# A change to a kernel

A Trainium2 kernel in raw Bass for eight cores. Each change is traced through the code before it is run; then its result is given, and at the end why.

## The inputs

From the reference program:

~~~python
kernel_name = 'mk_sandwich_d1_jaxref_1024_6b09c0'
def setup_inputs(seed: int = 0):
    np.random.seed(seed)
    _w = jnp.asarray
    def _L0_attn_setup():
        import jax, jax.numpy as jnp
        import numpy as np
        import math
        DIM_EMB = 1024
        KSQRT = math.sqrt(DIM_EMB)
        key = jax.random.key(seed)
        ks = jax.random.split(key, 7)
        b, t, e, d = (4, 4096, DIM_EMB, 1024)
        s = 1.0 / math.sqrt(e)
        return {'x': jax.random.normal(ks[0], (b, t, e), dtype=jnp.float32), 'Wq': jax.random.normal(ks[1], (d, e), dtype=jnp.float32) * s, 'bq': jax.random.normal(ks[2], (d,), dtype=jnp.float32) * s, 'Wk': jax.random.normal(ks[3], (d, e), dtype=jnp.float32) * s, 'bk': jax.random.normal(ks[4], (d,), dtype=jnp.float32) * s, 'Wv': jax.random.normal(ks[5], (d, e), dtype=jnp.float32) * s, 'bv': jax.random.normal(ks[6], (d,), dtype=jnp.float32) * s}
    _L0_attn_in = _L0_attn_setup()
    def _L0_ffn_setup():
        import jax, jax.numpy as jnp
        import numpy as np
        QB = 127.0
        EPS = 1e-05
        def _ste(x, q):
            return x + jax.lax.stop_gradient(q - x)
        def bitlinear(x, W, b):
            w_scale = jnp.clip(jnp.mean(jnp.abs(W)), EPS, None)
            Wq = _ste(W, jnp.clip(jnp.round(W / w_scale), -1.0, 1.0) * w_scale)
            x_scale = jnp.clip(jnp.max(jnp.abs(x), axis=-1, keepdims=True), EPS, None)
            xq = _ste(x, jnp.clip(jnp.round(x * (QB / x_scale)), -QB - 1.0, QB) * (x_scale / QB))
            return jnp.einsum('bnd,hd->bnh', xq, Wq) + b
        key = jax.random.key(seed)
        k0, k1, k2 = jax.random.split(key, 3)
        B, N, D = (8, 4096, 1024)
        H = int(D * 4.0)
        x = jax.random.normal(k0, (B, N, D), dtype=jnp.float32)
        W1 = jax.random.normal(k1, (H, D), dtype=jnp.float32) * 0.02
        b1 = jnp.zeros((H,), dtype=jnp.float32)
        W2 = jax.random.normal(k2, (D, H), dtype=jnp.float32) * 0.02
        b2 = jnp.zeros((D,), dtype=jnp.float32)
        return {'x': x, 'W1': W1, 'b1': b1, 'W2': W2, 'b2': b2}
    _L0_ffn_in = _L0_ffn_setup()
    _d = {
        "L0_attn_x": _L0_attn_in["x"],
        "L0_attn_Wq": _L0_attn_in["Wq"],
        "L0_attn_bq": _L0_attn_in["bq"],
        "L0_attn_Wk": _L0_attn_in["Wk"],
        "L0_attn_bk": _L0_attn_in["bk"],
        "L0_attn_Wv": _L0_attn_in["Wv"],
        "L0_attn_bv": _L0_attn_in["bv"],
        "L0_ffn_W1": _L0_ffn_in["W1"],
        "L0_ffn_b1": _L0_ffn_in["b1"],
        "L0_ffn_W2": _L0_ffn_in["W2"],
        "L0_ffn_b2": _L0_ffn_in["b2"],
    }
    _x0 = _d["L0_attn_x"]
    _d["L0_attn_x"] = jax.random.normal(jax.random.fold_in(jax.random.key(seed), 1), (1, 16384, 1024), dtype=_x0.dtype)
    del _x0
    return _d
~~~

## The kernel

This version passes the check below. Parts that the changes do not touch are left out, as marked.

~~~python
import numpy as np
from contextlib import ExitStack
import concourse.bass as bass
import concourse.mybir as mybir
from concourse.bass_utils import run_bass_kernel_spmd
F32 = mybir.dt.float32
F16 = mybir.dt.float16
BF16 = mybir.dt.bfloat16
F8 = mybir.dt.float8e4
AF = mybir.ActivationFunctionType
ALU = mybir.AluOpType
AX = mybir.AxisListType.X
P = 128
E = 1024
H = 4096
S_TOT = 16384
NCORES = 8
QOWN = S_TOT // NCORES
EC = E // P
HC = H // P
NT_OWN = QOWN // P
NT_ALL = S_TOT // P
NB = 2 * (S_TOT // E)
NU = 4 * NB
EPS = 1e-5
QB = 127.0
ROUND = 1536.0
KIB = 1024
A11, A12, A21, A22, S1, S2, S4 = 0, 4, 8, 12, 16, 20, 24
S3 = A21
LO, HI, T1, T2, T3 = 0, 8, 16, 20, 24
VRING = 20
FIRST_ABS, FIRST_TERN = 70, 97
def pieces(first, u):
    k = u - first
    if k < 0:
        return range(0)
    return range(min(64, k * 5 // 2), min(64, (k + 1) * 5 // 2))
def own(n):
    return 8 * (n // 8) + (n % 8) // 2 + 4 * (n % 2)
def build_program():
    nc = bass.Bass("TRN2", target_bir_lowering=False)
    x_in = nc.dram_tensor("x_in", [S_TOT, E], F32, kind="ExternalInput").ap()
    wq_in = nc.dram_tensor("wq_in", [E, E], F32, kind="ExternalInput").ap()
    wk_in = nc.dram_tensor("wk_in", [E, E], F32, kind="ExternalInput").ap()
    wvt = nc.dram_tensor("wvt", [E, E], F32, kind="ExternalInput").ap()
    w1t = nc.dram_tensor("w1t", [E, H], F32, kind="ExternalInput").ap()
    w2t = nc.dram_tensor("w2t", [H, E], F32, kind="ExternalInput").ap()
    bq_in = nc.dram_tensor("bq_in", [E], F32, kind="ExternalInput").ap()
    bk_in = nc.dram_tensor("bk_in", [E], F32, kind="ExternalInput").ap()
    bv_in = nc.dram_tensor("bv_in", [E], F32, kind="ExternalInput").ap()
    b1_in = nc.dram_tensor("b1_in", [H], F32, kind="ExternalInput").ap()
    b2_in = nc.dram_tensor("b2_in", [E], F32, kind="ExternalInput").ap()
    y_out = nc.dram_tensor("y_out", [QOWN, E], F32, kind="ExternalOutput").ap()
    xn_scr = nc.dram_tensor("xn_scr", [NT_ALL, P, E], F16, kind="Internal").ap()
    k_scr = nc.dram_tensor("k_scr", [64, P, 28, P], F16, kind="Internal").ap()
    gq_scr = nc.dram_tensor("gq_scr", [P, 4, 16, P], F16, kind="Internal").ap()
    zn_scr = nc.dram_tensor("zn_scr", [NT_OWN, P, E], F16, kind="Internal").ap()
    w1_scr = nc.dram_tensor("w1_scr", [EC, P, H], F8, kind="Internal").ap()
    w2_scr = nc.dram_tensor("w2_scr", [HC, P, E], F8, kind="Internal").ap()
    with ExitStack() as ctx:
        probe = nc.alloc_sbuf_tensor("base_probe", [P, 8], F32)
        SB_BASE = None
        for a_ in nc.m.functions[0].allocations:
            try:
                if a_.memorylocations[0].name == "base_probe":
                    SB_BASE = int(a_.memorylocations[0].addr)
# ... lines 68 to 70 left out
        SB_LIMIT = SB_BASE + 212832
        cursor = [(SB_BASE + 64 + 63) // 64 * 64]
        def region(nbytes):
            off = cursor[0]
            cursor[0] = off + (nbytes + 31) // 32 * 32
            assert cursor[0] <= SB_LIMIT, (cursor[0], SB_LIMIT)
            return off
        def at(name, shape, dtype, off):
            return nc.alloc_sbuf_tensor_at(name, list(shape), dtype,
                                           offset=off).ap()
        R_K = [0, 0]
        R_K[0] = region(28 * KIB)
        R_G = region(4 * KIB)
        R_X = region(16 * KIB)
        R_K[1] = region(28 * KIB)
        R_Q = region(28 * KIB)
        R_Z = region(32 * KIB)
        R_V = region(40 * KIB)
        R_C = region(8 * KIB)
        R_U = region(6 * KIB)
        R_P = region(4 * KIB)
        R_PT = region(4 * KIB)
        R_N = region(2 * KIB)
        kb = [at(f"kb{i}", [P, 4, 28, P], F16, R_K[i]) for i in range(2)]
        xst = [at(f"xst{i}", [P, 2, E], F32, R_X + 8 * KIB * i)
               for i in range(2)]
        xst += [at(f"xst{i + 2}", [P, 2, E], F32, R_K[1] + 8 * KIB * i)
                for i in range(2)]
        qa = at("qa", [P, 4, 28, P], F16, R_Q)
        z_acc = at("z_acc", [P, 8, E], F32, R_Z)
        vb = at("vb", [P, VRING, E], F16, R_V)
        cb = [at(f"cb{i}", [P, E], F32, R_C + 4 * KIB * i) for i in range(2)]
        p1s = at("p1s", [P, 512], F32, R_U)
        u2 = at("u2", [P, 512], F32, R_U + 2 * KIB)
        wb = at("wb", [P, 512], F32, R_U + 4 * KIB)
        pb = [at(f"pb{i}", [P, E], F16, R_P + 2 * KIB * i) for i in range(2)]
        pt = [at(f"pt{i}", [P, EC, P], F16, R_PT + 2 * KIB * i)
              for i in range(2)]
        wst = [at(f"wst{i}", [P, E], F32, R_X + (4 + 4 * i) * KIB)
               for i in range(3)]
        w16 = [at(f"w16{i}", [P, E], F16, o) for i, o in enumerate(
            (R_G, R_G + 2 * KIB, R_V + 38 * KIB))]
        w8 = [at(f"w8{i}", [P, E], F8, R_V + (32 + i) * KIB) for i in range(2)]
        zn = [[at(f"zn0{i}", [P, E], F16, R_X + 2 * KIB * i)
               for i in range(2)],
              [at("zn10", [P, E], F16, R_V + 38 * KIB),
               at("zn11", [P, E], F16, R_N)]]
        wq_f = at("wq_f", [P, EC, E], F32, R_K[1] + 16 * KIB)
        wk_f = [at(f"wk_f{i}", [P, 2, E], F32, o) for i, o in enumerate(
            (R_Q + 20 * KIB, R_K[0] + 16 * KIB, R_P, R_V + 24 * KIB))]
        wq_b = at("wq_b", [P, EC, E], BF16, R_Z)
        wk_b = at("wk_b", [P, EC, E], BF16, R_Z + 16 * KIB)
        m_lo = at("m_lo", [P, 4, E], BF16, R_V + 32 * KIB)
# ... lines 124 to 141 left out
        b2 = at("b2", [P, E], F32, R_V + 24 * KIB)
        xr = [at("xr0", [P, E], F32, R_U), at("xr1", [P, E], F32, R_V + 28 * KIB)]
        zt = [at("zt0", [P, EC, P], F16, R_U + 4 * KIB),
              at("zt1", [P, EC, P], F16, R_V + 36 * KIB)]
        xq = [at(f"xq{i}", [P, E], F16, R_P + 2 * KIB * i) for i in range(2)]
        xqt = [at(f"xqt{i}", [P, EC, P], F16, R_PT + 2 * KIB * i)
               for i in range(2)]
        hf = at("hf", [P, H], F32, R_Z)
        hq = at("hq", [P, H], F16, R_Z + 16 * KIB)
        hqt = at("hqt", [P, HC, P], F16, R_Z + 24 * KIB)
        def cols(name, shape):
            n = int(np.prod(shape))
            return at(name, [P] + list(shape), F32, region(4 * n))
        ones_f = cols("ones_f", [P])
        mhalf = cols("mhalf", [2])
        half = cols("half", [1])
        minus1 = cols("minus1", [2])
        c_round = cols("c_round", [1])
        c_unround = cols("c_unround", [1])
        ident = at("ident", [P, P], F16, region(2 * P))
        bqc = cols("bqc", [EC])
        bqb = at("bqb", [P, EC], BF16, region(2 * EC))
        bcol = cols("bcol", [EC])
        bqs = cols("bqs", [EC])
        bsq = cols("bsq", [EC])
        fsq = cols("fsq", [16])
        ftot = cols("ftot", [2])
# ... lines 169 to 205 left out
        s2 = cols("s2", [4])
        ps_a = ExitStack()
        X = [ps_a.enter_context(nc.psum_tensor(f"X{i}", [P, 512], F32))
             for i in range(4)]
        Z = [ps_a.enter_context(nc.psum_tensor(f"Z{i}", [P, 512], F32))
             for i in range(3)]
        tb = ps_a.enter_context(nc.psum_tensor("tb", [P, EC, P], F16))
        ps_a.close()
        ps_b = ExitStack()
        mb = [ps_b.enter_context(nc.psum_tensor(f"mb{i}", [P, 512], F32))
              for i in range(8)]
        ps_b.close()
        ps_c = ExitStack()
        gb = [ps_c.enter_context(nc.psum_tensor(f"gb{i}", [P, 512], F32))
              for i in range(4)]
        ts = [ps_c.enter_context(nc.psum_tensor(f"ts{i}", [P, EC, P], F16))
              for i in range(4)]
        ps_c.close()
        ps_d = ExitStack()
        pj = ps_d.enter_context(nc.psum_tensor("pj", [P, E], F32))
        dn = ps_d.enter_context(nc.psum_tensor("dn", [P, E], F32))
        up = [ps_d.enter_context(nc.psum_tensor(f"up{i}", [P, 512], F32))
              for i in range(3)]
        ps_d.close()
        def sem(name):
            return ctx.enter_context(nc.semaphore(name))
        g_self = sem("g_self")
        g_bq = sem("g_bq")
        g_id = sem("g_id")
        bqc_ld = sem("bqc_ld")
        wq_ld = [sem(f"wq_ld{i}") for i in range(4)]
# ... lines 237 to 250 left out
        kc_d = sem("kc_d")
        kc_a = sem("kc_a")
# ... lines 253 to 280 left out
        t_mm = sem("t_mm")
        a_tb = sem("a_tb")
# ... lines 283 to 325 left out
        def prod(u, k):
            return 7 * u + (1, 6, 5, 7, 2, 3, 4).index(k) + 1
        def landed(n, ring):
            return 16 * (n // ring + 1)
        def w_src(w):
            if w < 32:
                c, q = w // 4, w % 4
                return w1t[c * P:(c + 1) * P, q * E:(q + 1) * E]
            return w2t[(w - 32) * P:(w - 31) * P, :]
        def w_dst(w):
            if w < 32:
                c, q = w // 4, w % 4
                return w1_scr[c][:, q * E:(q + 1) * E]
            return w2_scr[w - 32]
        x_t = x_in.rearrange("(t p) e -> t p e", p=P)
        def rescaled(u):
            return max(0, u - 3) if u < 64 else 60 + max(0, u - 67)
        def vslot(bb, kt):
            if bb < 16:
                return (2 * (4 * bb + kt % 4) + kt // 4) % VRING
            return 8 * ((bb + 1) % 2) + kt
        def x_buf(p):
            if p in (2, 3):
                return p, 16
            return p % 2, 16 if p < 2 else 16 * (p // 2)
        order = []
        for u in range(NU):
# ... lines 353 to 358 left out
        for t in range(NT_OWN + 1):
# ... lines 360 to 362 left out
                order += [("x", t + 1)]
            if t + 3 < NT_OWN:
                order += [("z", t + 3)]
        turn = {what: n for n, what in enumerate(order)}
        def pair(p):
            return 8 * (p // 4 % 16) + p % 4, 8 * (p // 4 % 16) + p % 4 + 4
        def m_rows(e_):
            return m_lo[:, e_, :] if e_ < 4 else m_hi[:, e_ - 4, :]
        with nc.Block() as block:
            @block.gpsimd
            def _(g):
                g.memset(ones_f[:], 1.0).then_inc(g_self, 1)
                g.memset(mhalf[:], -0.5).then_inc(g_self, 1)
                g.memset(half[:], 0.5).then_inc(g_self, 1)
                g.memset(minus1[:], -1.0).then_inc(g_self, 1)
                g.memset(c_round[:], ROUND).then_inc(g_self, 1)
                g.memset(c_unround[:], -ROUND).then_inc(g_self, 1)
                g.memset(ident[:], 0.0).then_inc(g_id, 1)
                for c in range(EC):
                    g.dma_start(out=bqc[:, c:c + 1],
                                in_=bq_in[c * P:(c + 1) * P].rearrange(
                                    "(p o) -> p o", o=1)).then_inc(bqc_ld, 16)
                g.wait_ge(g_self, 6)
                g.wait_ge(bqc_ld, 16 * EC)
                g.tensor_scalar(out=bqb[:], in0=bqc[:], scalar1=1.0,
                                scalar2=0.0, op0=ALU.mult, op1=ALU.add
                                ).then_inc(g_bq, 1)
                g.wait_ge(g_id, 1)
                g.affine_select(out=ident[:], in_=ident[:],
                                compare_op=ALU.not_equal, fill=1.0, base=0,
                                pattern=[[-1, P]], channel_multiplier=1
                                ).then_inc(g_id, 1)
                n_g = [6]
                def done(ins):
                    ins.then_inc(g_self, 1)
                    n_g[0] += 1
                    g.wait_ge(g_self, n_g[0])
# ... lines 400 to 435 left out
                def key_sums(p):
                    k = kb[p // 4 % 2][:, p % 4]
                    if p < 8:
                        g.wait_ge(kc_d, p + 1)
                        g.wait_ge(kc_a, p + 1)
                    else:
                        g.wait_ge(a_tb, turn["k", p, 1] + 1)
                    g.tensor_tensor(out=k[:, T1:T1 + 4, :],
                                    in0=k[:, HI:HI + 4, :],
# ... lines 445 to 453 left out
                def last_key_sum(p):
                    k = kb[p // 4 % 2][:, p % 4]
                    g.tensor_tensor(out=k[:, HI:HI + 4, :],
                                    in0=k[:, LO + 4:LO + 8, :],
                                    in1=k[:, T2:T2 + 4, :], op=ALU.subtract
                                    ).then_inc(t_ok, 1)
# ... lines 460 to 479 left out
                def weight_load(n):
                    if n < 3:
                        g.wait_ge(a_xs, NT_ALL)
                    elif n < 67:
                        g.wait_ge(a_ab, n - 2)
                    else:
                        g.wait_ge(a_rw, n - 66)
                    g.dma_start(out=wst[n % 3][:], in_=w_src(n % 64)
                                ).then_inc(wl_ld[n % 3], 16)
# ... lines 489 to 512 left out
                def max_step(u):
                    bb, pr = u // 4, u % 4
                    if bb % 16 == 0:
                        return
                    g.wait_ge(d_nb, u + 1)
                    if rescaled(u) > 1:
                        g.wait_ge(a_al, rescaled(u) - 1)
                    g.tensor_tensor(out=dnb[:], in0=nbm[:, bb % 2, pr, :],
                                    in1=nbm[:, (bb + 1) % 2, pr, :],
                                    op=ALU.subtract).then_inc(g_dn, 1)
# ... lines 523 to 587 left out
                def add_x(t):
                    g.wait_ge(a_n2, t + 1)
                    g.wait_ge(xr_ld[t % 2], landed(t, 2))
                    if t >= 5:
                        g.wait_ge(y_st[t % 5], landed(t - 5, 5))
                    g.tensor_tensor(out=x2[t % 5][:], in0=zb[t % 2][:],
                                    in1=xr[t % 2][:], op=ALU.add
                                    ).then_inc(g_x2, 1)
                def add_y(t):
                    g.wait_ge(a_on, t + 1)
                    g.tensor_tensor(out=x2[t % 5][:], in0=ob[t % 2][:],
                                    in1=x2[t % 5][:], op=ALU.add
                                    ).then_inc(g_y, 1)
# ... lines 601 to 617 left out
            def _(s):
                def load_x(p):
                    i, _ = x_buf(p)
                    if p in (4, 5):
                        s.wait_ge(a_xs, 2 * (p - 4) + 2)
                    elif p > 5:
                        s.wait_ge(a_xs, 2 * (p - 2) + 2)
                    t = pair(p)[0]
                    s.dma_start(
                        out=xst[i][:],
                        in_=x_t[t:t + 5:4].rearrange("t p e -> p t e")
                    ).then_inc(x_ld[i], 16)
                def store_xn(p):
                    lo, t = 2 * p % VRING, pair(p)[0]
                    s.wait_ge(a_xs, 2 * p + 2)
                    s.dma_start(
                        out=xn_scr[t:t + 5:4].rearrange("t p e -> p t e"),
                        in_=vb[:, lo:lo + 2, :]).then_inc(xn_st[p % 4], 16)
                def store_k(p):
                    s.wait_ge(t_ok, p + 1)
                    s.dma_start(out=k_scr[p], in_=kb[p // 4 % 2][:, p % 4]
                                ).then_inc(k_st[p % 8], 16)
                def load_k(p):
                    bb = p // 4
                    s.wait_ge(k_st[p % 8], 16 * ((p - 64) // 8 + 1))
                    s.wait_ge(prod_mm, prod(4 * bb - 5, 4))
                    s.dma_start(out=kb[bb % 2][:, p % 4], in_=k_scr[p - 64]
                                ).then_inc(k_ld[bb % 2], 16)
                def load_v(bb):
                    b = bb - 16
                    for i in range(4):
                        s.wait_ge(xn_st[i], 16 * (b + 1))
                    s.wait_ge(pv, 16 * (bb - 1))
                    for h in range(2):
                        t0 = 8 * b + 4 * h
                        s.dma_start(
                            out=vb[:, vslot(bb, 4 * h):vslot(bb, 4 * h) + 4, :],
                            in_=xn_scr[t0:t0 + 4].rearrange("t p e -> p t e")
                        ).then_inc(v_ld[bb % 2], 16)
                def store_q(n):
                    if n % 2 == 0:
                        s.wait_ge(gt_d, n // 2 + 1)
                    else:
                        s.wait_ge(gt_a, n // 2 + 1)
                    s.dma_start(out=gq_scr[:, :, n % 16, :],
                                in_=gst[:, n % 8]
                                ).then_inc(gq_st[n % 8], 16)
                def store_zn(u, i):
                    k = 4 * (u // 64) + u % 4
                    s.wait_ge(d_zn[i], k + 1)
                    s.dma_start(out=zn_scr[2 * k + i], in_=zn[u // 64][i][:]
                                ).then_inc(zn_st[i], 16)
                def load_zl(t):
                    s.wait_ge(zn_st[t % 2], 16 * (t // 2 + 1))
                    if t >= 2:
                        s.wait_ge(t_mm, turn["z", t - 2] + 1)
                    else:
                        s.wait_ge(pv, 4 * 124)
                    s.dma_start(out=zl[t % 2][:], in_=zn_scr[t]
                                ).then_inc(zl_ld[t % 2], 16)
# ... lines 678 to 759 left out
                def load_xr(t):
                    s.wait_ge(g_x2, t - 1)
                    s.dma_start(out=xr[t % 2][:],
                                in_=x_t[own(t)]
                                ).then_inc(xr_ld[t % 2], 16)
                def store_y(t):
                    s.wait_ge(g_y, t + 1)
                    s.dma_start(out=y_out[own(t) * P:(own(t) + 1) * P, :],
                                in_=x2[t % 5][:]).then_inc(y_st[t % 5], 16)
# ... lines 769 to 785 left out
            def _(pe):
                for h in range(2):
                    cs = slice(h * 512, h * 512 + 512)
                    for d in range(EC):
                        if h == 0:
                            pe.wait_ge(wq_ct, d + 1)
                        pe.wait_ge(wk_ct, EC * h + d + 1)
                        for e_ in range(EC):
                            if h == 1 and d == 0 and e_ % 2 == 0:
                                pe.wait_ge(m_cpd, e_ // 2 + 1)
                            if h == 1 and d == 0 and e_ % 2 == 1:
                                pe.wait_ge(m_cpa, e_ // 2 + 1)
                            mm = pe.matmul(mb[e_][:],
                                           wq_b[:, d, e_ * P:(e_ + 1) * P],
                                           wk_b[:, d, cs], start=(d == 0),
                                           stop=(d == EC - 1))
                            if d == EC - 1:
                                mm.then_inc(m_mm, 1)
                pe.wait_ge(g_bq, 1)
                pe.wait_ge(m_cpa, 6)
                for c in range(EC):
                    for d in range(EC):
                        mm = pe.matmul(gb[3][:, c:c + 1],
                                       wk_b[:, d, c * P:(c + 1) * P],
                                       bqb[:, d:d + 1], start=(d == 0),
                                       stop=(d == EC - 1))
                mm.then_inc(bq_mm, 1)
                def own_keys(n):
                    lo = 2 * (n // 2) + n % 2
                    pe.wait_ge(a_xs, n + 1)
                    if n >= 4 and n % 2 == 0:
                        pe.wait_ge(kc_d, n // 2 - 1)
                    elif n >= 4:
                        pe.wait_ge(kc_a, n // 2 - 1)
                    for c in range(EC):
                        mm = pe.transpose(ts[n % 4][:, c, :],
                                          vb[:, lo, c * P:(c + 1) * P],
                                          ident[:])
                    mm.then_inc(t0_mm, 1)
                def query_rows(n):
                    b, i, c = n // 16, n // 8 % 2, n % 8
                    if n >= 4 and n % 2 == 0:
                        pe.wait_ge(gt_d, n // 2 - 1)
                    elif n >= 4:
                        pe.wait_ge(gt_a, n // 2 - 1)
                    if n % 16 == 0:
                        pe.wait_ge(kc_d, 4 * b + 4)
                        pe.wait_ge(kc_a, 4 * b + 4)
                    for e_ in range(EC):
                        mm = pe.matmul(gb[n % 4][:],
                                       m_rows(e_)[:, c * P:(c + 1) * P],
                                       kb[b][:, :, 8 * i + e_, :],
                                       start=(e_ == 0), stop=(e_ == EC - 1))
                    mm.then_inc(gt_mm, 1)
                pe.wait_ge(g_id, 2)
                pe.wait_ge(m_cpd, 8)
                pe.wait_ge(m_cpa, 8)
                for n in range(4):
                    own_keys(n)
                pe.wait_ge(d_ft, 1)
                pe.matmul(gb[2][:, 0:2], ones_f[:], ftot[:], start=True,
# ... lines 847 to 854 left out
                for n in range(16, 32):
                    query_rows(n)
                def product(bank, q, a, k, first, last):
                    for c in range(4):
                        mm = pe.matmul(bank[:], q[:, a + c, :], k[:, :, c, :],
                                       start=(first and c == 0),
                                       stop=(last and c == 3),
                                       skip_group_check=not first)
                    return mm
                def turn_tile(what, tile):
                    pe.wait_ge(a_tb, turn[what])
                    for c in range(EC):
                        mm = pe.transpose(tb[:, c, :],
                                          tile[:, c * P:(c + 1) * P],
                                          ident[:])
                    mm.then_inc(t_mm, 1)
                def turn_p(u, i):
                    pe.wait_ge(a_p[i], u + 1)
                    turn_tile(("p", u, i), pb[i])
                def turn_k(p, i):
                    pe.wait_ge(a_xs, 2 * p + i + 1)
                    turn_tile(("k", p, i), vb[:, 2 * p % VRING + i])
                def turn_z(t):
                    pe.wait_ge(zl_ld[t % 2], landed(t, 2))
                    turn_tile(("z", t), zl[t % 2])
                def scores(u):
                    bb, pr = u // 4, u % 4
                    q, k = qa[:, pr], kb[bb % 2]
                    if bb % 16 == 0:
                        pe.wait_ge(qs_ok, 4 * (bb // 16) + pr + 1)
# ... lines 885 to 891 left out
                    if u:
                        pe.wait_ge(a_c11, u)
                    product(X[0], q, A11, k[:, :, LO:LO + 4], True,
                            True).then_inc(prod_mm, 1)
                    if u:
# ... lines 897 to 921 left out
                def values(u, i, h):
                    bb, pr = u // 4, u % 4
                    n = 4 * u + 2 * i + h
                    pe.wait_ge(a_tb, turn["p", u, i] + 1)
                    if n >= 3:
                        pe.wait_ge(d_z, n - 2)
# ... lines 928 to 930 left out
                    for kt in range(EC):
                        mm = pe.matmul(Z[n % 3][:], pt[i][:, kt, :],
                                       vb[:, vslot(bb, kt), cs],
                                       start=(kt == 0), stop=(kt == EC - 1))
                    mm.then_inc(pv, 1)
                for u in range(NU):
                    scores(u)
# ... lines 938 to 958 left out
                def project(t):
                    bank = dn if t == 1 else pj
                    pe.wait_ge(a_tb, turn["z", t] + 1)
                    if t == 0:
                        pe.wait_ge(wv_ld, 16 * EC)
# ... lines 964 to 970 left out
                    for h in range(2):
                        cs = slice(h * 512, h * 512 + 512)
                        for e_ in range(EC):
                            mm = pe.matmul(bank[:, cs], zt[t % 2][:, e_, :],
                                           wv[:, e_, cs], start=(e_ == 0),
                                           stop=(e_ == EC - 1))
                    mm.then_inc(pj_mm, 1)
                def turn_x(t):
                    pe.wait_ge(a_xq, t + 1)
                    turn_tile(("x", t), xq[t % 2])
                def ff_up(t):
                    pe.wait_ge(a_tb, turn["x", t] + 1)
                    if t == 0:
                        pe.wait_ge(w1_ld, 16 * EC)
                    for j in range(8):
# ... lines 986 to 990 left out
                        for e_ in range(EC):
                            mm = pe.matmul(up[n % 3][:], xqt[t % 2][:, e_, :],
                                           w1[:, e_, j * 512:(j + 1) * 512],
                                           start=(e_ == 0),
                                           stop=(e_ == EC - 1))
                        mm.then_inc(up_mm, 1)
                        if t and j % 2 == 1:
                            k = j // 2
# ... lines 999 to 1001 left out
                def ff_down(t, k):
# ... lines 1003 to 1005 left out
                    elif k == 0:
                        pe.wait_ge(d_o, t)
                    pe.wait_ge(a_tb, turn["h", t, k] + 1)
                    for c in range(8 * k, 8 * k + 8):
                        for h in range(2):
                            cs = slice(h * 512, h * 512 + 512)
                            mm = pe.matmul(dn[:, cs], hqt[:, c, :],
                                           w2[:, c, cs], start=(c == 0),
                                           stop=(c == HC - 1))
                    mm.then_inc(dn_ck, 1)
                project(0)
                turn_p(NU - 1, 0)
# ... lines 1018 to 1043 left out
            def _(v):
                n_v = [0]
                def done(ins):
                    ins.then_inc(d_self, 1)
                    n_v[0] += 1
                    v.wait_ge(d_self, n_v[0])
# ... lines 1050 to 1062 left out
                def ln_pair(lp):
                    ln_tile(lp, 0)
                    ln_tile(lp, 1)
                def m_evict(h):
                    cs = slice(h * 512, h * 512 + 512)
                    for e_ in range(0, EC, 2):
                        v.wait_ge(m_mm, EC * h + e_ + 1)
                        v.tensor_copy(out=m_rows(e_)[:, cs], in_=mb[e_][:]
                                      ).then_inc(m_cpd, 1)
                def m_squares(h):
                    cs = slice(h * 512, h * 512 + 512)
                    for e_ in range(0, EC, 2):
                        k = 2 * e_ + h
                        v.wait_ge(m_cpd, 4 * h + e_ // 2 + 1)
                        done(v.scalar_tensor_tensor(
                            out=sq_d[:], in0=m_rows(e_)[:, cs], scalar=1.0,
                            in1=m_rows(e_)[:, cs], op0=ALU.mult, op1=ALU.mult,
                            accum_out=fsq[:, k:k + 1]))
                def cast_q(d):
                    v.wait_ge(wq_ld[d // 2], 16)
                    v.tensor_copy(out=wq_b[:, d, :], in_=wq_f[:, d, :]
                                  ).then_inc(wq_ct, 1)
                def own_keys(n):
                    v.wait_ge(t0_mm, n + 1)
                    v.tensor_copy(out=kb[n // 8][:, n // 2 % 4, LO:LO + 8, :],
                                  in_=ts[n % 4][:]).then_inc(kc_d, 1)
                def query_rows(n):
                    i, c = n // 8 % 2, n % 8
                    v.wait_ge(gt_mm, n + 1)
                    if n == 0:
                        v.wait_ge(g_sc, 1)
                    if n >= 24:
                        v.wait_ge(gq_st[n % 8], 16)
                    v.tensor_scalar(
                        out=qa[:, :, 8 * i + c, :] if n < 16 else gst[:, n % 8],
                        in0=gb[n % 4][:].rearrange("p (r t) -> p r t", r=4),
                        scalar1=gsc[:], scalar2=bqs[:, c:c + 1], op0=ALU.mult,
                        op1=ALU.add).then_inc(gt_d, 1)
# ... lines 1101 to 1221 left out
                def weight_scales():
                    v.wait_ge(ws_mm, 1)
                    v.tensor_scalar(out=wsc[:], in0=X[2][:, 0:2],
                                    scalar1=1.0 / (H * E), scalar2=EPS,
                                    op0=ALU.mult, op1=ALU.max
                                    ).then_inc(ws_cp, 1)
                    v.wait_ge(ws_cp, 1)
                    v.reciprocal(out=winv[:], in_=wsc[:])
                    v.tensor_scalar(out=dq[:], in0=wsc[:], scalar1=1.0 / QB,
                                    scalar2=None, op0=ALU.mult
                                    ).then_inc(ws_ok, 1)
                def clip(w):
                    v.wait_ge(a_rw, w + 1)
                    v.tensor_scalar(out=w16[w % 3][:], in0=w16[w % 3][:],
                                    scalar1=ROUND - 1.0, scalar2=ROUND + 1.0,
                                    op0=ALU.max, op1=ALU.min
                                    ).then_inc(d_cl, 1)
# ... lines 1239 to 1262 left out
                def stats(k, src):
                    v.bn_stats(out=f_st[:, k, 0, :], in_=src[:, 0:512])
                    done(v.bn_stats(out=f_st[:, k, 1, :],
                                    in_=src[:, 512:1024]))
                    v.bn_aggr(out=f_mv[:, k, :], in_=f_st[:, k, :, :]
                              ).then_inc(d_f[k], 1)
                def add_bv(t):
                    v.wait_ge(pj_mm, t + 1)
                    if t == 0:
                        v.wait_ge(bb_ld, 32)
                        for i in range(2):
                            v.wait_ge(a_p[i], NU)
                    if t >= 2:
                        v.wait_ge(a_xq, t - 1)
                    v.tensor_tensor(out=zb[t % 2][:],
                                    in0=dn[:] if t == 1 else pj[:], in1=bv[:],
                                    op=ALU.add).then_inc(d_a, 1)
                def stats_b(t):
                    v.wait_ge(d_a, t + 1)
                    if t:
                        v.wait_ge(a_n2, t)
                    stats(0, zb[t % 2])
                def stats_c(t):
                    v.wait_ge(g_x2, t + 1)
                    if t:
                        v.wait_ge(a_x3, t)
                    stats(1, x2[t % 5])
# ... lines 1290 to 1317 left out
                def h_max(t, k):
                    v.wait_ge(a_ge, 4 * t + k + 1)
                    v.reduce_max(out=hmx[:, k:k + 1],
                                 in_=hf[:, k * E:(k + 1) * E], axis=AX,
                                 apply_absolute_value=True).then_inc(d_am, 1)
                def quant_h(t):
                    c, c4 = slice(t % 2, t % 2 + 1), slice(t % 4, t % 4 + 1)
                    v.wait_ge(d_am, 4 * t + 4)
                    done(v.reduce_max(out=hm[:, c], in_=hmx[:], axis=AX))
                    done(v.tensor_scalar_max(out=hm[:, c], in0=hm[:, c],
                                              scalar1=EPS))
                    v.tensor_tensor(out=s2[:, c4], in0=hm[:, c],
                                    in1=dq[:, 1:2], op=ALU.mult)
                    done(v.reciprocal(out=hinv[:, c], in_=hm[:, c]))
                    v.tensor_scalar(out=hinv[:, c], in0=hinv[:, c], scalar1=QB,
                                    scalar2=None, op0=ALU.mult
                                    ).then_inc(d_cm, 1)
# ... lines 1335 to 1385 left out
            def _(a):
                def cast_k(h, d):
                    cs = slice(h * 512, h * 512 + 512)
                    a.wait_ge(wk_ld[h][d // 2], 16)
                    a.copy(out=wk_b[:, d, cs], in_=wk_f[d // 2][:, d % 2, cs]
                           ).then_inc(wk_ct, 1)
                def m_evict(h):
                    cs = slice(h * 512, h * 512 + 512)
                    for e_ in range(1, EC, 2):
                        a.wait_ge(m_mm, EC * h + e_ + 1)
                        a.copy(out=m_rows(e_)[:, cs], in_=mb[e_][:]
                               ).then_inc(m_cpa, 1)
                def m_squares(h):
                    cs = slice(h * 512, h * 512 + 512)
                    for e_ in range(1, EC, 2):
                        k = 2 * e_ + h
                        a.wait_ge(m_cpa, 4 * h + e_ // 2 + 1)
                        if 4 * h + e_ // 2:
                            a.wait_ge(a_sq, 4 * h + e_ // 2)
                        a.activation(out=sq_a[:, 0:512], in_=m_rows(e_)[:, cs],
                                     func=AF.Square,
                                     accum_out=fsq[:, k:k + 1]
                                     ).then_inc(a_sq, 1)
                def normalise(p):
                    r, lo = p % 2, 2 * p % VRING
                    b, _ = x_buf(p)
                    a.wait_ge(g_ln, p + 1)
# ... lines 1413 to 1416 left out
                    for i in range(2):
                        a.activation(out=vb[:, lo + i, :], in_=xst[b][:, i, :],
                                     func=AF.Identity,
                                     bias=lnb[:, r, i:i + 1],
                                     scale=rstd[:, r, i:i + 1]
                                     ).then_inc(a_xs, 1)
                def own_keys(n):
                    a.wait_ge(t0_mm, n + 1)
                    a.copy(out=kb[n // 8][:, n // 2 % 4, HI:HI + 8, :],
                           in_=ts[n % 4][:]).then_inc(kc_a, 1)
                def query_rows(n):
                    i, c = n // 8 % 2, n % 8
                    a.wait_ge(gt_mm, n + 1)
                    if n == 1:
                        a.wait_ge(g_sc, 1)
                        a.wait_ge(bq_cp, 2)
                    if n >= 24:
                        a.wait_ge(gq_st[n % 8], 16)
                    a.activation(
                        out=qa[:, :, 8 * i + c, :] if n < 16 else gst[:, n % 8],
                        in_=gb[n % 4][:].rearrange("p (r t) -> p r t", r=4),
                        func=AF.Identity, scale=gsc[:], bias=bqs[:, c:c + 1]
                    ).then_inc(gt_a, 1)
# ... lines 1440 to 1463 left out
                def turned_p(u, i):
                    a.wait_ge(t_mm, turn["p", u, i] + 1)
                    if u:
                        a.wait_ge(pv, 4 * u - 2 + 2 * i)
                    else:
                        for n in range(4 * i, 4 * i + 4):
                            a.wait_ge(gq_st[n], 32)
                    a.copy(out=pt[i][:], in_=tb[:]).then_inc(a_tb, 1)
                def turned_k(p, i):
                    bb = p // 4
                    a.wait_ge(t_mm, turn["k", p, i] + 1)
                    a.wait_ge(prod_mm, prod(4 * bb - 5, 4))
                    a.wait_ge(k_st[p % 8], 16 * (p // 8))
                    a.copy(out=kb[bb % 2][:, p % 4, 8 * i:8 * i + 8, :],
                           in_=tb[:]).then_inc(a_tb, 1)
                def turned_z(t):
                    a.wait_ge(t_mm, turn["z", t] + 1)
                    if t == 0:
                        a.wait_ge(d_c12, NU)
                        a.wait_ge(d_c22, NU)
                    if t >= 2:
                        a.wait_ge(pj_mm, t - 1)
                    a.copy(out=zt[t % 2][:], in_=tb[:]).then_inc(a_tb, 1)
                def turned_x(t):
                    a.wait_ge(t_mm, turn["x", t] + 1)
                    if t >= 2:
                        a.wait_ge(up_mm, 8 * (t - 1))
                    else:
                        a.wait_ge(pv, 4 * NU)
                    a.activation(out=xqt[t % 2][:], in_=tb[:],
                                 func=AF.Identity, bias=c_unround[:]
                                 ).then_inc(a_tb, 1)
                def turned_h(t, k):
                    a.wait_ge(t_mm, turn["h", t, k] + 1)
                    if t:
                        a.wait_ge(dn_ck, 4 * (t - 1) + k + 1)
                    a.activation(out=hqt[:, 8 * k:8 * k + 8, :], in_=tb[:],
                                 func=AF.Identity, bias=c_unround[:]
                                 ).then_inc(a_tb, 1)
                def rescale(u):
                    if u // 4 % 16 == 0:
                        return
                    a.wait_ge(g_dn, rescaled(u))
                    a.activation(out=alpha[:, u % 4, :], in_=dnb[:],
                                 func=AF.Exp).then_inc(a_al, 1)
                def weight_abs(w):
                    a.wait_ge(wl_ld[w % 3], landed(w, 3))
                    a.activation(out=wst[w % 3][:], in_=wst[w % 3][:],
                                 func=AF.Abs, accum_out=asum[:, w:w + 1]
                                 ).then_inc(a_ab, 1)
                def weight_round(w):
                    n, o = 64 + w, w // 32
                    a.wait_ge(wl_ld[n % 3], landed(n, 3))
                    if w == 0:
                        a.wait_ge(ws_ok, 1)
                    if w >= 3:
                        a.wait_ge(a_w8, w - 2)
                    a.activation(out=w16[w % 3][:], in_=wst[n % 3][:],
                                 func=AF.Identity, bias=c_round[:],
                                 scale=winv[:, o:o + 1]).then_inc(a_rw, 1)
                def weight_fp8(w):
                    a.wait_ge(d_cl, w + 1)
                    if w >= 2:
                        a.wait_ge(w8_st[w % 2], 16 * (w // 2))
                    a.activation(out=w8[w % 2][:], in_=w16[w % 3][:],
                                 func=AF.Identity, bias=c_unround[:], saturate=False
                                 ).then_inc(a_w8, 1)
                for u in range(NU):
                    bb, pr = u // 4, u % 4
                    a.wait_ge(prod_mm, prod(u, 1))
                    if u:
                        a.wait_ge(d_u2, u)
                    a.copy(out=p1s[:], in_=X[0][:]).then_inc(a_p1, 1)
                    if u:
                        turned_p(u - 1, 0)
# ... lines 1539 to 1558 left out
                    for i in range(2):
                        if u:
                            a.wait_ge(t_mm, turn["p", u - 1, i] + 1)
                        else:
                            for n in range(8):
# ... lines 1564 to 1574 left out
                def norm_b(t):
                    a.wait_ge(g_f[0], t + 1)
                    a.activation(out=zb[t % 2][:], in_=zb[t % 2][:],
                                 func=AF.Identity, bias=f_nb[:, 0:1],
                                 scale=f_rs[:, 0:1]).then_inc(a_n2, 1)
                def norm_c(t):
                    a.wait_ge(g_f[1], t + 1)
                    a.activation(out=zb[t % 2][:], in_=x2[t % 5][:],
                                 func=AF.Identity, bias=f_nb[:, 1:2],
                                 scale=f_rs[:, 1:2]).then_inc(a_x3, 1)
                def norm_o(t):
                    a.wait_ge(g_f[2], t + 1)
                    a.activation(out=ob[t % 2][:], in_=ob[t % 2][:],
                                 func=AF.Identity, bias=f_nb[:, 2:3],
                                 scale=f_rs[:, 2:3]).then_inc(a_on, 1)
                def round_x(t):
                    a.wait_ge(d_d, t + 1)
                    if t == 0:
                        for i in range(2):
                            a.wait_ge(t_mm, turn["p", NU - 1, i] + 1)
                    if t >= 2:
                        a.wait_ge(t_mm, turn["x", t - 2] + 1)
                    a.activation(out=xq[t % 2][:], in_=zb[t % 2][:],
                                 func=AF.Identity, bias=c_round[:],
                                 scale=xinv[:, t % 2:t % 2 + 1]
                                 ).then_inc(a_xq, 1)
                def gelu(t, k):
                    a.wait_ge(d_hb, 8 * t + 2 * k + 2)
                    a.activation(out=hf[:, k * E:(k + 1) * E],
                                 in_=hf[:, k * E:(k + 1) * E], func=AF.Gelu
                                 ).then_inc(a_ge, 1)
                def round_h(t, k):
                    if k == 0:
                        a.wait_ge(d_cm, t + 1)
                    if t:
                        a.wait_ge(t_mm, turn["h", t - 1, k] + 1)
                    a.activation(out=hq[:, k * E:(k + 1) * E],
                                 in_=hf[:, k * E:(k + 1) * E],
                                 func=AF.Identity, bias=c_round[:],
                                 scale=hinv[:, t % 2:t % 2 + 1]
                                 ).then_inc(a_hq, 1)
# ... lines 1616 to 1645 left out
_NC_CACHE = {}
# ... lines 1647 to 1675 left out
~~~

## The check

Each version is built for the chip and then run in the instruction-level simulator with its race detector on. The run must end, and the outputs must be finite and agree with the reference within bounds. A version can fail by a data race, a semaphore race, a deadlock, NaN or inf, wrong values, a read of memory that it has not written, or a refusal by the build. The simulator fills memory that was never written with NaN and refuses most reads of bytes that still belong to an earlier tile. The race detector takes semaphore waits and drains, with what follows from them, as order. Queue order serves between TensorE's matmuls and transposes, except in the row-tile case below; on another engine it does not order a compute instruction's write after an earlier compute instruction's read, whatever the distance. It also counts as data races, when nothing orders them, two engines on one PSUM bank and 32-partition quadrant, reads included; two matmuls from different row tiles of one tiling mode into one bank and quadrant; and two Pool instructions in which different Q7 cores both read or both write the same 16 partitions, the cores being counted from each operand's start partition. A wait on an engine's compute instruction covers its earlier compute instructions. Most reads of SBUF or PSUM bytes last written under another tensor's name are refused, padding included.

## Change 1, to the kernel above

~~~diff
--- before.py
+++ after.py
@@ -99,6 +99,7 @@
         qa = at("qa", [P, 4, 28, P], F16, R_Q)
         z_acc = at("z_acc", [P, 8, E], F32, R_Z)
         vb = at("vb", [P, VRING, E], F16, R_V)
+        vw = at("vw", [P, VRING, E // 2], F32, R_V)
         cb = [at(f"cb{i}", [P, E], F32, R_C + 4 * KIB * i) for i in range(2)]
         p1s = at("p1s", [P, 512], F32, R_U)
         u2 = at("u2", [P, 512], F32, R_U + 2 * KIB)
@@ -159,6 +160,7 @@
         c_round = cols("c_round", [1])
         c_unround = cols("c_unround", [1])
         ident = at("ident", [P, P], F16, region(2 * P))
+        ident_w = cols("ident_w", [P])
         bqc = cols("bqc", [EC])
         bqb = at("bqb", [P, EC], BF16, region(2 * EC))
         bcol = cols("bcol", [EC])
@@ -211,6 +213,16 @@
              for i in range(3)]
         tb = ps_a.enter_context(nc.psum_tensor("tb", [P, EC, P], F16))
         ps_a.close()
+        ps_w = ExitStack()
+        for i in range(7):
+            ps_w.enter_context(nc.psum_tensor(f"under{i}", [P, 512], F32))
+        tw = ps_w.enter_context(nc.psum_tensor("tw", [P, 4, P], F32))
+        ps_w.close()
+        ps_p = ExitStack()
+        for i in range(7):
+            ps_p.enter_context(nc.psum_tensor(f"beneath{i}", [P, 512], F32))
+        tp = ps_p.enter_context(nc.psum_tensor("tp", [P, 4, 2 * P], F16))
+        ps_p.close()
         ps_b = ExitStack()
         mb = [ps_b.enter_context(nc.psum_tensor(f"mb{i}", [P, 512], F32))
               for i in range(8)]
@@ -218,9 +230,15 @@
         ps_c = ExitStack()
         gb = [ps_c.enter_context(nc.psum_tensor(f"gb{i}", [P, 512], F32))
               for i in range(4)]
-        ts = [ps_c.enter_context(nc.psum_tensor(f"ts{i}", [P, EC, P], F16))
-              for i in range(4)]
+        tsp = [ps_c.enter_context(nc.psum_tensor(f"tsp{i}", [P, 4, 2 * P], F16))
+               for i in range(4)]
         ps_c.close()
+        ps_v = ExitStack()
+        for i in range(4):
+            ps_v.enter_context(nc.psum_tensor(f"below{i}", [P, 512], F32))
+        tsw = [ps_v.enter_context(nc.psum_tensor(f"tsw{i}", [P, 4, P], F32))
+               for i in range(4)]
+        ps_v.close()
         ps_d = ExitStack()
         pj = ps_d.enter_context(nc.psum_tensor("pj", [P, E], F32))
         dn = ps_d.enter_context(nc.psum_tensor("dn", [P, E], F32))
@@ -366,6 +384,11 @@
         turn = {what: n for n, what in enumerate(order)}
         def pair(p):
             return 8 * (p // 4 % 16) + p % 4, 8 * (p // 4 % 16) + p % 4 + 4
+        def emb(e_):
+            o = 256 * (e_ // 2) + e_ % 2
+            return slice(o, o + 255, 2)
+        def apart(bank):
+            return bank[:].rearrange("p c (t s) -> p c s t", s=2)
         def m_rows(e_):
             return m_lo[:, e_, :] if e_ < 4 else m_hi[:, e_ - 4, :]
         with nc.Block() as block:
@@ -378,6 +401,7 @@
                 g.memset(c_round[:], ROUND).then_inc(g_self, 1)
                 g.memset(c_unround[:], -ROUND).then_inc(g_self, 1)
                 g.memset(ident[:], 0.0).then_inc(g_id, 1)
+                g.memset(ident_w[:], 0.0).then_inc(g_id, 1)
                 for c in range(EC):
                     g.dma_start(out=bqc[:, c:c + 1],
                                 in_=bq_in[c * P:(c + 1) * P].rearrange(
@@ -387,7 +411,11 @@
                 g.tensor_scalar(out=bqb[:], in0=bqc[:], scalar1=1.0,
                                 scalar2=0.0, op0=ALU.mult, op1=ALU.add
                                 ).then_inc(g_bq, 1)
-                g.wait_ge(g_id, 1)
+                g.wait_ge(g_id, 2)
+                g.affine_select(out=ident_w[:], in_=ident_w[:],
+                                compare_op=ALU.not_equal, fill=1.0, base=0,
+                                pattern=[[-1, P]], channel_multiplier=1
+                                ).then_inc(g_id, 1)
                 g.affine_select(out=ident[:], in_=ident[:],
                                 compare_op=ALU.not_equal, fill=1.0, base=0,
                                 pattern=[[-1, P]], channel_multiplier=1
@@ -796,7 +824,7 @@
                             if h == 1 and d == 0 and e_ % 2 == 1:
                                 pe.wait_ge(m_cpa, e_ // 2 + 1)
                             mm = pe.matmul(mb[e_][:],
-                                           wq_b[:, d, e_ * P:(e_ + 1) * P],
+                                           wq_b[:, d, emb(e_)],
                                            wk_b[:, d, cs], start=(d == 0),
                                            stop=(d == EC - 1))
                             if d == EC - 1:
@@ -806,7 +834,7 @@
                 for c in range(EC):
                     for d in range(EC):
                         mm = pe.matmul(gb[3][:, c:c + 1],
-                                       wk_b[:, d, c * P:(c + 1) * P],
+                                       wk_b[:, d, emb(c)],
                                        bqb[:, d:d + 1], start=(d == 0),
                                        stop=(d == EC - 1))
                 mm.then_inc(bq_mm, 1)
@@ -817,10 +845,10 @@
                         pe.wait_ge(kc_d, n // 2 - 1)
                     elif n >= 4:
                         pe.wait_ge(kc_a, n // 2 - 1)
-                    for c in range(EC):
-                        mm = pe.transpose(ts[n % 4][:, c, :],
-                                          vb[:, lo, c * P:(c + 1) * P],
-                                          ident[:])
+                    for c in range(4):
+                        mm = pe.transpose(tsw[n % 4][:, c, :],
+                                          vw[:, lo, c * P:(c + 1) * P],
+                                          ident_w[:])
                     mm.then_inc(t0_mm, 1)
                 def query_rows(n):
                     b, i, c = n // 16, n // 8 % 2, n % 8
@@ -833,11 +861,11 @@
                         pe.wait_ge(kc_a, 4 * b + 4)
                     for e_ in range(EC):
                         mm = pe.matmul(gb[n % 4][:],
-                                       m_rows(e_)[:, c * P:(c + 1) * P],
+                                       m_rows(e_)[:, emb(c)],
                                        kb[b][:, :, 8 * i + e_, :],
                                        start=(e_ == 0), stop=(e_ == EC - 1))
                     mm.then_inc(gt_mm, 1)
-                pe.wait_ge(g_id, 2)
+                pe.wait_ge(g_id, 4)
                 pe.wait_ge(m_cpd, 8)
                 pe.wait_ge(m_cpa, 8)
                 for n in range(4):
@@ -873,7 +901,12 @@
                     turn_tile(("p", u, i), pb[i])
                 def turn_k(p, i):
                     pe.wait_ge(a_xs, 2 * p + i + 1)
-                    turn_tile(("k", p, i), vb[:, 2 * p % VRING + i])
+                    pe.wait_ge(a_tb, turn["k", p, i])
+                    for c in range(4):
+                        mm = pe.transpose(tw[:, c, :],
+                                          vw[:, 2 * p % VRING + i,
+                                             c * P:(c + 1) * P], ident_w[:])
+                    mm.then_inc(t_mm, 1)
                 def turn_z(t):
                     pe.wait_ge(zl_ld[t % 2], landed(t, 2))
                     turn_tile(("z", t), zl[t % 2])
@@ -1084,8 +1117,10 @@
                                   ).then_inc(wq_ct, 1)
                 def own_keys(n):
                     v.wait_ge(t0_mm, n + 1)
-                    v.tensor_copy(out=kb[n // 8][:, n // 2 % 4, LO:LO + 8, :],
-                                  in_=ts[n % 4][:]).then_inc(kc_d, 1)
+                    v.tensor_copy(
+                        out=kb[n // 8][:, n // 2 % 4, LO:LO + 8, :].rearrange(
+                            "p (c s) t -> p c s t", s=2),
+                        in_=apart(tsp[n % 4])).then_inc(kc_d, 1)
                 def query_rows(n):
                     i, c = n // 8 % 2, n % 8
                     v.wait_ge(gt_mm, n + 1)
@@ -1422,8 +1457,10 @@
                                      ).then_inc(a_xs, 1)
                 def own_keys(n):
                     a.wait_ge(t0_mm, n + 1)
-                    a.copy(out=kb[n // 8][:, n // 2 % 4, HI:HI + 8, :],
-                           in_=ts[n % 4][:]).then_inc(kc_a, 1)
+                    a.copy(
+                        out=kb[n // 8][:, n // 2 % 4, HI:HI + 8, :].rearrange(
+                            "p (c s) t -> p c s t", s=2),
+                        in_=apart(tsp[n % 4])).then_inc(kc_a, 1)
                 def query_rows(n):
                     i, c = n // 8 % 2, n % 8
                     a.wait_ge(gt_mm, n + 1)
@@ -1474,8 +1511,10 @@
                     a.wait_ge(t_mm, turn["k", p, i] + 1)
                     a.wait_ge(prod_mm, prod(4 * bb - 5, 4))
                     a.wait_ge(k_st[p % 8], 16 * (p // 8))
-                    a.copy(out=kb[bb % 2][:, p % 4, 8 * i:8 * i + 8, :],
-                           in_=tb[:]).then_inc(a_tb, 1)
+                    a.copy(
+                        out=kb[bb % 2][:, p % 4, 8 * i:8 * i + 8, :].rearrange(
+                            "p (c s) t -> p c s t", s=2),
+                        in_=apart(tp)).then_inc(a_tb, 1)
                 def turned_z(t):
                     a.wait_ge(t_mm, turn["z", t] + 1)
                     if t == 0:
~~~

### Trace

1. The hunks, in order.
 - `vw`: `[P, 20, 512]` F32 at `R_V`, the address of `vb` `[P, 20, 1024]` F16.
 - `ident_w`: F32 identity of 128 columns, +512 bytes per partition.
 - `tw` F32 and `tp` F16: both in PSUM bank 7, where `tb` is.
 - `ts` becomes `tsp` (F16, banks 4-7); `tsw` (F32) covers the same banks.
 - `emb(e_)` and `apart(bank)`: helpers for stride-2 embeddings and for splitting halves.
 - Pool: one more memset and one more `affine_select` on `g_id`; waits become 2 (Pool) and 4 (PE).
 - PE: `wq_b`, `wk_b` and `m_rows` are sliced by `emb`; `own_keys` and `turn_k` make 4 fp32 transposes instead of 8 fp16 ones.
 - VectorE/ScalarE: `own_keys` copies read `apart(tsp[n % 4])`; `turned_k` reads `apart(tp)`.

2. Sizes. `vw` takes 20 * 512 * 4 = 40 KiB, all of `R_V`. `tsw` and `tw` take 4 * 128 * 4 = 2048 bytes, and `tsp` and `tp` 4 * 256 * 2 = 2048: one bank each. Seven `under` tensors put `tw` in bank 7; four `below` tensors put `tsw` in banks 4-7. The named regions total 200 KiB, and the column tensors are partly left out, so the growth of 512 bytes cannot be summed; it is small.

3. Does the permutation agree on both sides? fp32 column `c*128 + j` of a row holds fp16 elements `256c + 2j` and `256c + 2j + 1`. After the transpose, partition j, column t of `tsw[:, c, :]` holds that pair for token t. `"p c (t s) -> p c s t"` sends half s to `kb` row `2c + s`. So row e_ on partition j is embedding `256*(e_//2) + e_%2 + 2j`. `emb(0)` is 0:255:2, 128 elements; `emb(3)` is 257:512:2; `emb(7)` is 769:1024:2, last element 1023. They match.

4. Does the query side use the same order? `mb[e_]` takes `wq_b[:, d, emb(e_)]`, so the rows of `m_rows(e_)` follow `emb(e_)` while its columns stay natural. `query_rows` contracts `m_rows(e_)[:, emb(c)]` with `kb[b][:, :, 8 * i + e_, :]`: partition orders agree, and the output partitions are `emb(c)`. The bias column from `wk_b[:, d, emb(c)]` has that order too. `qa` chunk c then meets `kb` chunk c. `fsq` sums squares and does not depend on order. The arithmetic closes on the printed lines; `scores`, `query_sums` and `key_sums` are partly left out.

5. `g_id`: the memsets bring it to 2; `g.wait_ge(g_id, 2)` holds both `affine_select`s until both memsets are complete; these bring it to 4, and `pe.wait_ge(g_id, 4)` precedes the first transpose. All increments come from Pool, and no printed wait can be met by the wrong set. Closed.

6. Is the transpose legal? Input, identity and output are all F32 and the output is 128 columns in one bank. The Trainium skill's PSUM page says transposes write the input dtype uncast, and that VectorE and ScalarE may read PSUM in any dtype at a multiple of its element size. Halves at 2-byte addresses satisfy that. The copies have three free dims on both sides, `c s t` of 4, 2, 128. No refusal shows there.

7. Ordering of `turn_k`. `turn_tile` used to wait `a_tb >= turn[what]`; the new body keeps `pe.wait_ge(a_tb, turn["k", p, i])`. So bank 7 has been evacuated before `tw` is written, and `turned_k` waits `t_mm >= turn["k", p, i] + 1` before reading. One `t_mm` increment follows the fourth transpose, as one followed the eighth before. In `own_keys`, n = 0..3 use banks 4-7 freshly, and n = 4 waits `kc_d >= 1`, the copy of n = 0; n = 5 waits `kc_a >= 1`; n = 15 waits `kc_a >= 6`, the copy of n = 11. Ordering closes.

8. Who writes the bytes of `vw`, under that name? The printed writer of what the transposes read is ScalarE's `normalise`: `a.activation(out=vb[:, lo + i, :], ...)`, incrementing `a_xs`. No printed line writes `vw`. PE's `own_keys(0)` waits `a_xs >= 1` and reads `vw[:, 0, 0:128]`, that is bytes 0..511 of slot 0, which `normalise(0)` has just written as `vb`. Those bytes carry the name `vb`. The check refuses most reads of bytes last written under another tensor's name. `vw` is a separate allocation made by `at("vw", ...)`, not a reinterpreted view of `vb`.

9. Could some write under `vw` come in between? Parts of `normalise` and `kernel` are left out, but the hunks add `vw` only as the operand of two transposes, and the name did not exist before the change, so no unseen unchanged line can write it. The suspicion stands on every schedule.

10. The same question for PSUM. `own_keys` on PE writes `tsw[n % 4]`; VectorE reads `apart(tsp[0])` for n = 0, ScalarE `apart(tsp[1])` for n = 1. `tsp` is never written by anything: the only writer of `ts`, the old transpose, has been removed. The same holds for `tp`: PE writes `tw`, ScalarE reads `tp`. Two more reads under a foreign name, each later than the one in step 8.

11. Does raw bit traffic matter otherwise? A packed pair is an fp32 pattern that is NaN only if the upper fp16 has exponent 31; normalised rows have finite values, so that does not arise. Subnormal pairs, where the upper half is tiny, could only matter if flushed; the Trainium skill does not say for a transpose. This comes later than step 8 in any case.

12. Ranking. Waits, indices, bank sizes and embedding order hold. The certain fault, met first, is PE's `own_keys(0)` reading through `vw` bytes that ScalarE wrote through `vb`; behind it come the `tsp` reads of `tsw` bytes and the `tp` reads of `tw` bytes. The forecast is a refused read of bytes belonging to another tensor, early in the simulated run.

Verdict before the run: it reads memory that it has not written, or goes out of bounds (chance of passing: 8 in 100).

### Result

The version read memory that it had not written, or went out of bounds.

~~~text
RuntimeError: Attempt to read data for psum tensor tsp1 (id: 38) accessed memory that's potentially conflicting with
  - tsw1 (line 239, 
~~~

## Trying a fix

Step 10 found it: tsp1, read by ScalarE's copy, holds bytes written as tsw1; the message is cut after line 239. The repair gives both dtypes one tensor: tsp and tp become views of tsw and tw, and vw a view of vb, the suspicion of step 8.

~~~diff
--- before.py
+++ after.py
@@ -100,5 +100,5 @@
         z_acc = at("z_acc", [P, 8, E], F32, R_Z)
         vb = at("vb", [P, VRING, E], F16, R_V)
-        vw = at("vw", [P, VRING, E // 2], F32, R_V)
+        vw = vb.bitcast(F32)
         cb = [at(f"cb{i}", [P, E], F32, R_C + 4 * KIB * i) for i in range(2)]
         p1s = at("p1s", [P, 512], F32, R_U)
@@ -219,9 +219,5 @@
         tw = ps_w.enter_context(nc.psum_tensor("tw", [P, 4, P], F32))
         ps_w.close()
-        ps_p = ExitStack()
-        for i in range(7):
-            ps_p.enter_context(nc.psum_tensor(f"beneath{i}", [P, 512], F32))
-        tp = ps_p.enter_context(nc.psum_tensor("tp", [P, 4, 2 * P], F16))
-        ps_p.close()
+        tp = tw[:].bitcast(F16)
         ps_b = ExitStack()
         mb = [ps_b.enter_context(nc.psum_tensor(f"mb{i}", [P, 512], F32))
@@ -231,6 +227,4 @@
         gb = [ps_c.enter_context(nc.psum_tensor(f"gb{i}", [P, 512], F32))
               for i in range(4)]
-        tsp = [ps_c.enter_context(nc.psum_tensor(f"tsp{i}", [P, 4, 2 * P], F16))
-               for i in range(4)]
         ps_c.close()
         ps_v = ExitStack()
@@ -240,4 +234,5 @@
                for i in range(4)]
         ps_v.close()
+        tsp = [bank[:].bitcast(F16) for bank in tsw]
         ps_d = ExitStack()
         pj = ps_d.enter_context(nc.psum_tensor("pj", [P, E], F32))
~~~

Each read now goes through the tensor that was written: tsw, tw or vb. Addresses, bank sizes and waits stay as they were, and no space is added. The new risk is the view itself: bitcast has to halve or double the last dimension, 1024 to 512 and 128 to 256, and no printed line shows that. Left-out score code and packed subnormal words in the transpose remain smaller risks. Chance of passing: 72 in 100.

The patched version passed the check.

The run confirms that one tensor for each transpose's output, written as F32 and read through its bitcast to F16, passes (bank 7 still holds `tb` beside `tw`); it was not run on a chip. The patch only quiets the check: addresses, waits and copies are as before, and nothing of the change is given up. No run tested the `tp` or `vw` hunk alone; the failed run had already passed the first `vw` reads, so the need for `vw = vb.bitcast(F32)` is unproven.

## Why change 1 failed

The check's description gives the rule: most reads of SBUF or PSUM bytes last written under another tensor's name are refused. Before the change the transposes wrote `ts` and `tb`, and the copies read those same tensors. On the printed lines a chip would get the same bytes from the failing and the patched version, since PSUM is addressed physically and `t0_mm` is attached to the last transpose; only the checker objects. That is not run on a chip.

The trace in hindsight. The forecast of a refused read was right, and step 10 reached the reported pair.

Step 12 is false in "met first, is PE's `own_keys(0)` reading through `vw`": the reported read waits for `t0_mm` to reach 2, after the `vw` reads of tiles 0 and 1 have been made. Step 8 applied the rule for names to `vw`, and step 12 called that fault certain, which is false as well: the run went past those reads and stopped at the PSUM pair. Why the SBUF alias was not reported is not shown. The patched version makes `vw` a view too.

The sizes of step 2, the strides of step 3 and the semaphore counts of steps 5 and 7 hold. Steps 4 and 9 touched left-out lines, but the pass supports the permutation. Step 11's doubt about subnormals on a chip remains open.

To carry over. When a change writes a PSUM bank in one dtype and reads it in another, check that both operands are views of one tensor; most reads through a second allocation of bytes written through the first are refused by this check even when the bytes and waits agree.
